# A change to a kernel

A Trainium2 kernel in raw Bass. Each change is traced through the code before it is run; then its result is given, and at the end why.

## The inputs

The reference program's inputs, by name, type and shape:

~~~text
x: float32 [3327, 256]
adj: int32 [3327, 3327]
L0_gnn_W_self: float32 [256, 256]
L0_gnn_b_self: float32 [256]
L0_gnn_W_nb: float32 [256, 256]
L0_gnn_b_nb: float32 [256]
L0_gnn_W_comb: float32 [512, 256]
L0_gnn_b_comb: float32 [256]
L0_ffn_router_w: float32 [64, 256]
L0_ffn_bias: float32 [64]
L0_ffn_shared_w_gate: float32 [2, 128, 256]
L0_ffn_shared_w_up: float32 [2, 128, 256]
L0_ffn_shared_w_down: float32 [2, 256, 128]
L0_ffn_w_gate: float32 [64, 128, 256]
L0_ffn_w_up: float32 [64, 128, 256]
L0_ffn_w_down: float32 [64, 256, 128]
L1_gnn_W: float32 [256, 256]
L1_gnn_a1: float32 [256]
L1_gnn_a2: float32 [256]
L1_ffn_gate_weight: float32 [256, 16]
L1_ffn_w1: float32 [16, 256, 256]
L1_ffn_b1: float32 [16, 256]
L1_ffn_w2: float32 [16, 256, 256]
L1_ffn_b2: float32 [16, 256]
~~~

## The kernel

This version passes the check below. Parts that the changes do not touch are left out, as marked.

~~~python
from contextlib import ExitStack
import concourse.bass as bass
from concourse import mybir
P = 128
N = 3327
D = 256
KC = D // P
T = (N + P - 1) // P
NP = T * P
PAD = N - (T - 1) * P
GT = 2
G = T // GT
GW = GT * P
EPS = 1e-5
E0, K0, SH = 64, 6, 2
CAP0 = max(1, int(N * K0 * 2.0 / E0))
B0 = (CAP0 + P - 1) // P
# ... lines 18 to 20 left out
E1 = 16
CAP1 = N // E1 * 2
B1 = (CAP1 + P - 1) // P
# ... lines 24 to 37 left out
class Chain:
    def __init__(self, eng, sem):
        self.eng, self.sem, self.n, self.loop = eng, sem, 0, None
    def inc(self, ins):
        ins.then_inc(self.sem, 1)
        self.n += 1
    def wait(self):
        if self.loop is None:
            self.eng.wait_ge(self.sem, self.n)
        else:
            i, per = self.loop
            self.eng.wait_ge(self.sem, i * per + self.n)
def pipelined(eng, n, parts, chain=None):
    late = max(off for _, off in parts)
    early = min(off for _, off in parts)
    def step(s, base=None):
        for fn, off in parts:
            k = s - off
            if base is not None:
                fn(base + k, k % 2, False)
            elif 0 <= k < n:
                fn(k, k % 2, k < 2)
    lo, hi = late + 2, n + early
    pairs = max((hi - lo) // 2, 0)
    before = 0
    for s in range(early, lo):
        before = chain.n if chain else 0
        step(s)
    if pairs > 1:
        if chain:
            per, start = chain.n - before, chain.n
        with eng.Fori(0, pairs) as i:
            if chain:
                chain.loop = (i, 2 * per)
            step(lo, base=i * 2)
            step(lo + 1, base=i * 2)
        if chain:
            assert chain.n == start + 2 * per, (chain.n, start, per)
            chain.loop = None
            chain.n = start + 2 * per * pairs
        lo += 2 * pairs
    for s in range(lo, n + late):
        step(s)
# ... lines 81 to 88 left out
def cols(k, width):
    return bass.ds(k * width, width)
def bc(ap, shape, axis):
    return ap.unsqueeze(axis).broadcast_to(shape)
def build(nc, d, out, ids, nbuf, ybuf, rbuf):
    top = ExitStack()
    with top:
        def sem(name):
            return top.enter_context(nc.semaphore(name))
        def sems(name, n):
            return [sem(f"{name}{i}") for i in range(n)]
# ... lines 100 to 102 left out
        banks = [top.enter_context(nc.psum_tensor(f"bank{i}", [P, 512], F32)) for i in range(8)]
        _ctx, sb = stage()
# ... lines 105 to 107 left out
        ones = sb("ones", [P, P], F32)
        ones16 = sb("ones16", [P, P], BF16)
        before = sb("before", [P, P], BF16)
# ... lines 111 to 128 left out
        m_ctx, sb = stage()
        M = sb("M", [P, T, NP], U8)
        lg_ctx, sb = stage()
        LG = sb("LG", [P, T, E0], F32)
        ctx, sb = stage()
# ... lines 134 to 161 left out
        ctx, sb = stage()
# ... lines 163 to 169 left out
        ex_T = [sb(f"ex_T{i}", [P, KC, S0], F32) for i in range(2)]
# ... lines 171 to 175 left out
        ctx, sb = stage()
# ... lines 177 to 181 left out
        in1, sb = stage()
# ... lines 183 to 199 left out
        in1, sb = stage()
        PB = sb("PB", [P, NP], F32)
        QB = sb("QB", [P, NP], F32)
        MM = sb("MM", [P, 6, T], F32)
        dgn = [sb(f"dgn{i}", [P, 4, P], F32) for i in range(2)]
        in2, sb = stage()
# ... lines 206 to 213 left out
        ctx, sb = stage()
# ... lines 215 to 221 left out
        LOW = sb("LOW", [P, T, E1], F32)
# ... lines 223 to 232 left out
        oh1 = [sb(f"oh1{i}", [P, E1, P], F16) for i in range(2)]
        inblock = sb("inblock", [P, T, E1, B1], F16)
        R8 = sb("R8", [P, T, E1, B1, 2], F16)
        LI = sb("LI", [P, E1, B1], F32)
        GI = sb("GI", [P, E1, B1], U32)
        SI = sb("SI", [P, E1, B1], U32)
# ... lines 239 to 245 stand in the diff
        fy = [sb(f"fy{i}", [P, B1, D], F32) for i in range(2)]
        in1.close()
        ctx.close()
        stage_end = sem("stage_end")
        dve_done, act_done, pool_done = sem("dve_done"), sem("act_done"), sem("pool_done")
        x_in, w0_in, adj_in = sem("x_in"), sem("w0_in"), sems("adj_in", 2)
        consts = sem("consts")
        var_ready, std_ready = sem("var_ready"), sem("std_ready")
        fold_done, fold_copied = sem("fold_done"), sem("fold_copied")
        xs_ready, mask_ready, agg_done, agg_read = sem("xs_ready"), sem("mask_ready"), sem("agg_done"), sem("agg_read")
        sa_ready, saT_done, saT_copied, comb_done, x1_ready = (
            sem("sa_ready"), sem("saT_done"), sem("saT_copied"), sem("comb_done"), sem("x1_ready"))
        m_kept, vr_ready, sd_ready, xn_ready, xn_out = (
            sem("m_kept"), sem("vr_ready"), sem("sd_ready"), sem("xn_ready"), sems("xn_out", 2))
        x1T_done, x1T_copied, lg_done, lg_copied, oh_made, pos_done, pos_read, rows_ready = (
            sem("x1T_done"), sem("x1T_copied"), sem("lg_done"), sem("lg_copied"), sem("oh_made"), sem("pos_done"),
            sem("pos_read"), sem("rows_ready"))
        zero_ready, zero_out, ids_out, ids_in, zrow_ready = (
            sem("zero_ready"), sem("zero_out"), sem("ids_out"), sem("ids_in"), sem("zrow_ready"))
        exp_in, exp_out = sem("exp_in"), sem("exp_out")
        w1_in, xg_in, xT_done, xT_copied = sem("w1_in"), sems("xg_in", 2), sem("xT_done"), sem("xT_copied")
        hgu_done, sg_ready, acs_ready, sd_done, sd_read = (
            sem("hgu_done"), sem("sg_ready"), sem("acs_ready"), sem("sd_done"), sem("sd_read"))
        exin, exw, exwd = sems("exin", 2), sems("exw", 2), sems("exwd", 2)
        exT_done, exT_copied, exT_mid, exgu_done, exsg_ready, exac_ready, exy_done, exy_copied = (
            sem("exT_done"), sem("exT_copied"), sem("exT_mid"), sem("exgu_done"), sem("exsg_ready"), sem("exac_ready"),
            sem("exy_done"), sem("exy_copied"))
        exy_out = sems("exy_out", 2)
        y6_in, dgc_ready = sems("y6_in", 2), sem("dgc_ready")
        w2_in, va_done, va_copied, sq_sum, bound_done, bound_ready = (
            sem("w2_in"), sem("va_done"), sem("va_copied"), sem("sq_sum"), sem("bound_done"), sem("bound_ready"))
        vc_ready, sc_ready, gx_ready, gxT_done, gxT_copied, h_done, h_copied = (
            sem("vc_ready"), sem("sc_ready"), sem("gx_ready"), sem("gxT_done"), sem("gxT_copied"), sem("h_done"),
            sem("h_copied"))
        h_ones = sem("h_ones")
        hs_done, accT_done, accT_read = sem("hs_done"), sem("accT_done"), sem("accT_read")
        dgn_ready, pb_done, pb_copied = sem("dgn_ready"), sem("pb_done"), sem("pb_copied")
        at1_ready, at2_ready, ate_ready, atp_ready, atp_used, blk_done, blk_read = (
            sem("at1_ready"), sem("at2_ready"), sem("ate_ready"), sem("atp_ready"), sem("atp_used"),
            sem("blk_done"), sem("blk_read"))
        w3_in, fxg_ready, fxT_done, fxT_copied, fl_done, fl_read = (
            sem("w3_in"), sem("fxg_ready"), sem("fxT_done"), sem("fxT_copied"), sem("fl_done"), sem("fl_read"))
        fx_kept = sem("fx_kept")
        aff_in, aff_out, xr_ready, xr_out, x3_out = (
            sem("aff_in"), sem("aff_out"), sem("xr_ready"), sem("xr_out"), sem("x3_out"))
# ... lines 291 to 297 stand in the diff
        block = top.enter_context(nc.Block())
        def end_stage(eng, k):
            eng.drain().then_inc(stage_end, 1)
            eng.wait_ge(stage_end, 5 * k)
        out_rows = out[0:(T - 1) * P, :].rearrange("(t p) d -> p t d", p=P)
        @block.sync
        def _(sp):
# ... lines 305 to 315 left out
            def store_xn(k, par, first):
                sp.wait_ge(xn_ready, k + 1)
                sp.dma_start(nbuf[cols(k, P), :], xnb[par][:, :, :].rearrange("p a b -> p (a b)")
# ... lines 319 to 321 left out
            pipelined(sp, T, [(load_adj, -2), (store_xn, 2)])
# ... lines 323 to 325 left out
            sp.dma_start(EI[:, :, :], ids.rearrange("(e p b) o -> p e (b o)", p=P, b=B0)).then_inc(ids_in, 16)
# ... lines 327 to 336 left out
            def store_expert(k, par, first):
                sp.wait_ge(exy_copied, 3 * k + 3)
                sp.dma_start(ybuf[bass.ds(k * S0, S0), :].rearrange("(p b) d -> p (b d)", p=P),
                             ex_y[par][:, :, :].rearrange("p b d -> p (b d)")).then_inc(exy_out[par], 16)
            pipelined(sp, E0, [(load_up, -1), (store_expert, 1), (load_down, -1)])
            for s in exy_out:
                sp.wait_ge(s, 16 * E0 // 2)
# ... lines 344 to 350 left out
            def load_xn(k, par, first):
                if not first:
                    sp.wait_ge(xT_done, k - 1)
                sp.dma_start(xg[par][:, :, :].rearrange("p c b -> p (c b)"), nbuf[cols(k, P), :]
                             ).then_inc(xg_in[par], 16)
            pipelined(sp, T, [(load_xn, 0)])
            end_stage(sp, 3)
            end_stage(sp, 4)
            sp.dma_start(gw[:, :, :], d["gate_w"]).then_inc(w3_in, 16)
# ... lines 360 to 377 stand in the diff
            c = Chain(pool, pool_done)
            c.inc(pool.memset(ident[:, :], 0.0))
            pool.memset(zero[:, :], 0).then_inc(zero_ready, 1)
            c.inc(pool.memset(before[:, :], 0.0))
            c.inc(pool.memset(notbefore[:, :], 1.0))
            pool.memset(ones[:, :], 1.0).then_inc(consts, 1)
            pool.memset(ones16[:, :], 1.0).then_inc(consts, 1)
            pool.memset(XS[:, :, ONE:LO], 1.0).then_inc(consts, 1)
            pool.iota(iota64[:, :], [[1, E0]], base=0, channel_multiplier=0,
# ... lines 387 to 408 left out
            pool.affine_select(out=tail[:, :], in_=tail[:, :], compare_op=ALU.is_ge, fill=SKIP, base=CAP1 - 1,
                               pattern=[[-P, B1]], channel_multiplier=-1).then_inc(consts, 1)
            pool.wait_ge(consts, 14)
            pool.wait_ge(zero_out, 16)
            for t in range(T):
                pool.wait_ge(rows_ready, t + 1)
                for k in range(K0):
                    pool.indirect_dma_start(
                        ids[:, :], bass.IndirectOffsetOnAxis(ap=DS[:, t, k:k + 1], axis=0), tokens[:, t:t + 1], None,
                        bounds_check=E0 * S0 - 1, oob_is_err=False).then_inc(ids_out, 16)
# ... lines 419 to 422 left out
            for e in range(E0):
                if e >= 2:
                    pool.wait_ge(exT_done, 3 * e - 3)
                for b in range(B0):
                    pool.indirect_dma_start(
                        ex_in[e % 2][:, b, :], None, nbuf[:, :], bass.IndirectOffsetOnAxis(ap=EI[:, e, b:b + 1], axis=0),
                        bounds_check=NP - 1, oob_is_err=False).then_inc(exin[e % 2], 16)
            end_stage(pool, 2)
            for t in range(T):
                if t >= 2:
                    pool.wait_ge(sd_done, t - 1)
                for k in range(K0):
                    pool.indirect_dma_start(
                        Y6[t % 2][:, k, :], None, ybuf[:, :], bass.IndirectOffsetOnAxis(ap=DG[:, t, k:k + 1], axis=0),
                        bounds_check=ZROW, oob_is_err=False).then_inc(y6_in[t % 2], 16)
            end_stage(pool, 3)
            end_stage(pool, 4)
# ... lines 440 to 446 stand in the diff
                        bounds_check=NP - 1, oob_is_err=False).then_inc(fx_in[e % 2], 16)
# ... lines 448 to 453 stand in the diff
                for b in range(B1):
# ... lines 455 to 462 stand in the diff
        def _(act):
            c = Chain(act, act_done)
            def norm_root(n):
                act.wait_ge(var_ready, n)
                act.activation(stat[:, 1, :], stat[:, 0, :], ACT.Sqrt).then_inc(std_ready, 1)
            norm_root(1)
            act.wait_ge(fold_done, 2)
            act.copy(WF[:, 0:KC, :].rearrange("p c n -> p (c n)"), banks[6][:, :]).then_inc(fold_copied, 1)
            act.copy(WF[:, KC:2 * KC, :].rearrange("p c n -> p (c n)"), banks[7][:, :]).then_inc(fold_copied, 1)
            def copy_saT(k, par, first):
# ... lines 473 to 475 left out
                act.copy(saT[par][:, :, :].rearrange("p a b -> p (a b)"), banks[2][:, :]).then_inc(saT_copied, 1)
            def keep_mask(k, par, first):
                act.wait_ge(mask_ready, 2 * k + 2)
                act.copy(M[:, :, cols(k, P)], mt[par][:, :, :]).then_inc(m_kept, 1)
# ... lines 480 to 482 left out
            def copy_x1T(k, par, first):
# ... lines 484 to 486 left out
                act.copy(xTb[par][:, :, :].rearrange("p a b -> p (a b)"), banks[4][:, 0:D]).then_inc(x1T_copied, 1)
            def copy_logits(k, par, first):
                act.wait_ge(lg_done, k + 1)
                if not first:
                    act.wait_ge(oh_made, k - 1)
                act.copy(lgb[par][:, :], banks[5][:, 0:E0]).then_inc(lg_copied, 1)
                act.wait_ge(lg_copied, 2 * k + 1)
                act.copy(LG[:, k, :], lgb[par][:, :]).then_inc(lg_copied, 1)
            pipelined(act, T, [(root, 2), (keep_mask, -1), (copy_saT, 1), (copy_logits, 3), (copy_x1T, 2)])
            end_stage(act, 1)
# ... lines 497 to 511 stand in the diff
                for h in range(2):
                    act.wait_ge(exgu_done, 2 * k + h + 1)
                    act.activation(ex_sg[par][:, cols(h, S0 // 2)], banks[2 + 2 * h][:, 0:S0 // 2],
                                   ACT.Silu).then_inc(exsg_ready, 1)
            def copy_exy(k, par, first):
                if not first:
                    act.wait_ge(exy_out[par], (k - par) * 8)
                for j in range(3):
                    nb = min(2, B0 - 2 * j)
# ... lines 521 to 527 stand in the diff
            act.wait_ge(bound_done, 1)
            act.activation(SC[:, 1:2], banks[5][:, 0:1], ACT.Sqrt, scale=1.02 * D).then_inc(bound_ready, 1)
            def copy_xT(k, par, first):
                act.wait_ge(xT_done, k + 1)
                if not first:
                    act.wait_ge(hgu_done, 2 * k - 2)
                act.copy(xT[par][:, :, :].rearrange("p a b -> p (a b)"), banks[0][:, 0:D]).then_inc(xT_copied, 1)
# ... lines 535 to 543 left out
            def copy_gxT(k, par, first):
# ... lines 545 to 547 left out
                act.copy(gxT[par][:, :, :].rearrange("p a b -> p (a b)"), banks[1][:, 0:D]).then_inc(gxT_copied, 1)
            def copy_h(k, par, first):
                act.wait_ge(h_done, k + 1)
                act.copy(H[:, k, 0:D], banks[6 + par][:, 0:D]).then_inc(h_copied, 1)
                act.copy(SD[:, k, :], banks[6 + par][:, D:D + 2]).then_inc(h_copied, 1)
            pipelined(act, T, [(root_c, 2), (copy_xT, -1), (silu_shared, 0), (copy_gxT, 2), (copy_h, 2)])
            end_stage(act, 3)
            def copy_pb(k):
                act.wait_ge(pb_done, k + 1)
                o, w = ABLOCKS[k // 2]
                act.copy((PB, QB)[k % 2][:, o:o + w], banks[k % 2][:, 0:w]).then_inc(pb_copied, 1)
# ... lines 559 to 561 left out
            for bi, (o, w) in enumerate(ABLOCKS):
                base = T * bi
                def attend_sum(k, par, first):
                    if not first or bi:
                        act.wait_ge(at2_ready, k + base - 1)
                    act.activation(at1[par][:, 0:w], PB[:, o:o + w], ACT.Identity,
                                   bias=dcol[:, 0, k:k + 1] if isinstance(k, int) else dcol[:, 0, bass.ds(k, 1)]
# ... lines 569 to 572 left out
                pipelined(act, T, [(attend_sum, 0), (attend_exp, 1)])
            end_stage(act, 4)
            norm_root(2)
            def copy_fxT(k, par, first):
# ... lines 577 to 579 left out
                act.copy(fxT[par][:, :, :].rearrange("p a b -> p (a b)"), banks[par][:, :]).then_inc(fxT_copied, 1)
            def keep_fx(k, par, first):
                act.wait_ge(fxg_ready, k + 1)
                act.copy(XR[:, cols(k, GT), 0:D],
                         fxg[par][:, :, :].rearrange("p (t c) b -> p t (c b)", t=GT)).then_inc(fx_kept, 1)
            pipelined(act, G, [(copy_fxT, 0), (keep_fx, 0)])
# ... lines 586 to 588 left out
            act.wait_ge(w3_in, 48)
            def gelu(k, par, first):
                if not first:
                    act.wait_ge(fy_done, 2 * k - 2)
                for h in range(KC):
                    act.wait_ge(fh_done, 2 * k + h + 1)
# ... lines 595 to 599 left out
        def _(dve):
            c = Chain(dve, dve_done)
            norms = [0]
            def layer_norm():
# ... lines 604 to 615 left out
                dve.tensor_scalar(stat[:, 0, :], stat[:, 0, :], EPS, None, ALU.add).then_inc(var_ready, 1)
# ... lines 617 to 641 left out
            dve.tensor_tensor(BF[:, :], banks[5][0:1, 0:D], bcomb[:, :], ALU.add).then_inc(fold_copied, 1)
# ... lines 643 to 650 left out
            def mean_of_neighbours(k, par, first):
# ... lines 652 to 659 left out
                dve.tensor_scalar(sa[par][:, KC:2 * KC, :].rearrange("p a b -> p (a b)"), banks[par][:, 0:D],
                                  dg[par][:, 1:2], None, ALU.mult).then_inc(sa_ready, 1)
            def residual0(k, par, first):
                dve.wait_ge(comb_done, k + 1)
                dve.scalar_tensor_tensor(X[:, k, :], banks[3][:, 0:D], 0.0, X[:, k, :], ALU.max,
                                         ALU.add).then_inc(x1_ready, 1)
# ... lines 666 to 672 left out
                dve.tensor_scalar(mv[par][:, 1:2], mv[par][:, 1:2], EPS, None, ALU.add).then_inc(vr_ready, 1)
            def norm1(k, par, first):
# ... lines 675 to 680 left out
                dve.tensor_scalar(xnb[par][:, :, :].rearrange("p a b -> p (a b)"), X[:, k, :], mv[par][:, 0:1],
                                  sd[par][:, 1:2], ALU.subtract, ALU.mult).then_inc(xn_ready, 1)
            def choose(k, par, first):
# ... lines 684 to 693 left out
                dve.tensor_tensor(OH[par][:, :, :], iota64[:, :].unsqueeze(1).broadcast_to([P, K0, E0]),
                                  ix8b[par][:, 0:K0].unsqueeze(2).broadcast_to([P, K0, E0]),
                                  ALU.is_equal).then_inc(oh_made, 1)
            def assign(k, par, first):
                dve.wait_ge(pos_done, k + 1)
                dve.tensor_tensor(OHP[:, :, :], OH[par][:, :, :],
                                  banks[6][:, 0:E0].unsqueeze(1).broadcast_to([P, K0, E0]), ALU.mult).then_inc(pos_read, 1)
                dve.wait_ge(pos_read, k + 1)
                c.inc(dve.tensor_reduce(r6[:, 0, :], OHP[:, :, :], AX, ALU.add))
                c.wait()
                c.inc(dve.tensor_scalar(VAL[:, k, :], r6[:, 0, :], float(CAP0), None, ALU.is_lt))
                c.inc(dve.scalar_tensor_tensor(r6[:, 1, :], ix8b[par][:, 0:K0], float(S0), r6[:, 0, :], ALU.mult, ALU.add))
                c.wait()
                c.inc(dve.tensor_scalar(r6[:, 2, :], VAL[:, k, :], -SKIP, SKIP, ALU.mult, ALU.add))
                c.inc(dve.scalar_tensor_tensor(r6[:, 3, :], r6[:, 1, :], -float(ZROW), VAL[:, k, :], ALU.add, ALU.mult))
                c.wait()
                dve.tensor_tensor(DS[:, k, :], r6[:, 1, :], r6[:, 2, :], ALU.add).then_inc(rows_ready, 1)
                c.inc(dve.tensor_scalar(DG[:, k, :], r6[:, 3, :], float(ZROW), None, ALU.add))
            pipelined(dve, T, [(mean_of_neighbours, 1), (residual0, 2), (masks, -1), (norm1, 2), (choose, 4),
                               (assign, 5)], c)
            end_stage(dve, 1)
            dve.tensor_tensor(EXs[:, :, :], LG[:, :, :], MX8[:, :, 0:1].broadcast_to([P, T, E0]),
                              ALU.subtract).then_inc(exp_in, 1)
            dve.tensor_tensor(EX6[:, :, :], MX8[:, :, 0:K0], MX8[:, :, 0:1].broadcast_to([P, T, K0]),
                              ALU.subtract).then_inc(exp_in, 1)
            dve.wait_ge(exp_out, 2)
            c.inc(dve.tensor_reduce(stat[:, 0, :], EXs[:, :, :], AX, ALU.add))
            c.inc(dve.tensor_reduce(stat[:, 1, :], EX6[:, :, :], AX, ALU.add))
            c.wait()
            c.inc(dve.scalar_tensor_tensor(stat[:, 0, :], stat[:, 0, :], 1e-9, stat[:, 1, :], ALU.mult, ALU.add))
# ... lines 724 to 726 left out
            c.inc(dve.tensor_tensor(G6[:, :, :], EX6[:, :, :], bc(stat[:, 1, :], [P, T, K0], 2), ALU.mult))
            def copy_exT1(k, par, first):
                if not first:
                    dve.wait_ge(exgu_done, 2 * k - 2)
                dve.wait_ge(exT_done, 3 * k + 2)
                dve.tensor_copy(ex_T[par][:, :, 2 * P:4 * P],
                                banks[(par + 1) % 2][:, :].rearrange("p (c n) -> p c n", c=KC)).then_inc(exT_mid, 1)
            def gate_expert(k, par, first):
                if not first:
                    dve.wait_ge(exy_done, 3 * k - 3)
                for h in range(2):
# ... lines 738 to 744 stand in the diff
            dve.wait_ge(va_copied, 1)
            dve.wait_ge(h_ones, 1)
            c.inc(dve.tensor_tensor(SC[:, 4:6], W2[:, :, D + 1], W2[:, :, D + 1], ALU.mult))
            c.inc(dve.tensor_scalar(H[:, T - 1, D:HW], H[:, T - 1, D:HW], padm[:, 0:1], None, ALU.mult))
            c.wait()
            dve.tensor_tensor(SC[:, 6:7], SC[:, 4:5], SC[:, 5:6], ALU.add).then_inc(sq_sum, 1)
            dve.wait_ge(bound_ready, 1)
            def gate_shared(k, par, first):
                if not first:
                    dve.wait_ge(sd_done, k - 1)
                for s in range(SH):
                    dve.wait_ge(sg_ready, 2 * k + s + 1)
                    dve.scalar_tensor_tensor(acs[par][:, s, :], banks[2 + s][:, P:2 * P], 1.0 / SH, sgs[par][:, s, :],
                                             ALU.mult, ALU.mult).then_inc(acs_ready, 1)
            def diagonal(k, par, first):
                if not first:
                    dve.wait_ge(sd_done, k - 1)
                dve.tensor_tensor(dgc[par][:, :, :], bc(ident[:, :], [P, K0, P], 1), bc(G6[:, k, :], [P, K0, P], 2),
                                  ALU.mult).then_inc(dgc_ready, 1)
            def add_ffn(k, par, first):
                dve.wait_ge(sd_done, k + 1)
                dve.tensor_tensor(X[:, k, :], banks[4 + par][:, 0:D], X[:, k, :], ALU.add).then_inc(sd_read, 1)
# ... lines 767 to 773 left out
                dve.tensor_scalar(mvc[par][:, 1:2], mvc[par][:, 1:2], EPS, None, ALU.add).then_inc(vc_ready, 1)
            def norm2(k, par, first):
# ... lines 776 to 780 left out
                dve.tensor_scalar(gx[par][:, :, :].rearrange("p a b -> p (a b)"), X[:, k, :], mvc[par][:, 0:1],
                                  sdc[par][:, 1:2], ALU.subtract, ALU.mult).then_inc(gx_ready, 1)
            def best(k, par, first):
                dve.wait_ge(h_copied, 2 * k + 2)
                c.inc(dve.tensor_scalar(dcol[:, 2, bass.ds(k, 1)], SD[:, k, 1:2], SC[:, 1:2], 1.0, ALU.add, ALU.add))
                c.wait()
                c.inc(dve.scalar_tensor_tensor(acc[:, :], M[:, k, :], dcol[:, 2, bass.ds(k, 1)], acc[:, :], ALU.mult,
                                               ALU.max))
            pipelined(dve, T, [(norm2, 2), (gate_shared, 0), (diagonal, 0), (best, 3), (add_ffn, 1)], c)
            c.inc(dve.tensor_copy(dcol[:, 0, :], SD[:, :, 1]))
            c.inc(dve.tensor_scalar(dcol[:, 1, :], SD[:, :, 1], ALPHA, None, ALU.mult))
# ... lines 792 to 794 left out
            for j, (o, w) in enumerate(ABLOCKS):
                dve.wait_ge(accT_done, j + 1)
                ins = dve.tensor_reduce(MM[:, 0, o // P:(o + w) // P],
                                        banks[j % 2][:, 0:w].rearrange("p (a b) -> p a b", b=P), AX, ALU.max)
                ins.then_inc(accT_read, 1)
            dve.wait_ge(accT_read, len(ABLOCKS))
            c.inc(dve.tensor_scalar(MM[:, 1, :], MM[:, 0, :], SC[:, 1:2], -1.0, ALU.subtract, ALU.add))
            c.wait()
            c.inc(dve.tensor_tensor(MM[:, 1, :], MM[:, 1, :], SD[:, :, 0], ALU.add))
            c.wait()
            c.inc(dve.scalar_tensor_tensor(MM[:, 2, :], MM[:, 1, :], ALPHA, MM[:, 1, :], ALU.mult, ALU.max))
            c.wait()
            c.inc(dve.tensor_tensor(MM[:, 3, :], SD[:, :, 0], MM[:, 2, :], ALU.subtract))
            c.inc(dve.scalar_tensor_tensor(MM[:, 4, :], SD[:, :, 0], ALPHA, MM[:, 2, :], ALU.mult, ALU.subtract))
            c.wait()
            for k in range(2 * len(ABLOCKS)):
# ... lines 811 to 813 left out
                for q in range(w // P):
                    ins = dve.tensor_scalar(dgn[k % 2][:, q, :], ident[:, :],
# ... lines 816 to 818 left out
                ins.then_inc(dgn_ready, 1)
            dve.wait_ge(pb_copied, 2 * len(ABLOCKS))
            for bi, (o, w) in enumerate(ABLOCKS):
# ... lines 822 to 829 left out
                def attend_mask(k, par, first):
# ... lines 831 to 833 left out
                    dve.scalar_tensor_tensor(atp[par][:, 0:w], at2[par][:, 0:w], 1.0, M[:, k, o:o + w], ALU.min,
                                             ALU.mult).then_inc(atp_ready, 1)
                pipelined(dve, T, [(attend_max, 0), (attend_mask, 1)])
                dve.wait_ge(blk_done, bi + 1)
                for q in range(w // P):
                    t = o // P + q
                    src = banks[4 * (bi % 2) + q]
                    nb = num[q % 2]
# ... lines 842 to 884 left out
            def two_bits(i):
# ... lines 886 to 902 left out
                c.inc(dve.tensor_tensor(stepi[:, :], stepf[:, 0, :], stepf[:, 2, :], ALU.add))
# ... lines 904 to 915 left out
            c.inc(dve.tensor_tensor(SL[:, :, :], SL[:, :, :], bc(banks[7][:, 0:E1], [P, T, E1], 1), ALU.add))
            c.wait()
            c.inc(dve.scalar_tensor_tensor(SL[:, :, :], SL[:, :, :], float(CAP1), S16[:, :, :], ALU.is_lt, ALU.mult))
            c.wait()
            dve.tensor_tensor(S16[:, :, :], A16[:, :, :], SL[:, :, :], ALU.add).then_inc(sel1_ready, 1)
            dve.wait_ge(sel1_done, 2)
            c.inc(dve.scalar_tensor_tensor(SL[:, :, :].rearrange("p t e -> p (t e)"), banks[6][:, 0:w], 1.0,
                                           S16[:, :, :].rearrange("p t e -> p (t e)"), ALU.add, ALU.mult))
            c.wait()
            c.inc(dve.tensor_scalar(SLI[:, :, :], SL[:, :, :], -1.0, None, ALU.add))
# ... lines 926 to 933 left out
            c.inc(dve.tensor_tensor(inblock[:, :, :, :].rearrange("p t e b -> p (t e) b"),
                                    bc(HB[:, :, :].rearrange("p t e -> p (t e)"), [P, w, B1], 2),
                                    bc(slots16[:, 0:B1], [P, w, B1], 1), ALU.is_equal))
            c.wait()
            c.inc(dve.tensor_tensor(R8[:, :, :, :, 0].rearrange("p t e b -> p t (e b)"),
                                    inblock[:, :, :, :].rearrange("p t e b -> p t (e b)"),
                                    bc(tokp[:, :, 0], [P, T, E1 * B1], 2), ALU.mult))
            c.inc(dve.tensor_tensor(R8[:, :, :, :, 1].rearrange("p t e b -> p t (e b)"),
                                    inblock[:, :, :, :].rearrange("p t e b -> p t (e b)"),
                                    bc(tokp[:, :, 1], [P, T, E1 * B1], 2), ALU.mult))
            c.wait()
            def one_hot(t, par, first):
                if not first:
                    dve.wait_ge(oh_used, t - 1)
                for e in range(E1):
                    ins = dve.tensor_scalar(oh1[par][:, e, :], slots16[:, 0:P], LOW[:, t, e:e + 1], None, ALU.is_equal)
                ins.then_inc(oh_ready, 1)
            pipelined(dve, T, [(one_hot, 0)])
            dve.wait_ge(lt_done, 1)
            LT = banks[4][:, 0:E1 * B1 * 2].rearrange("p (e b n) -> p e b n", e=E1, b=B1)
            c.inc(dve.tensor_scalar(LI[:, :, :], LT[:, :, :, 0], float(P), None, ALU.mult))
            c.wait()
            c.inc(dve.tensor_tensor(LI[:, :, :], LI[:, :, :], LT[:, :, :, 1], ALU.add))
            c.wait()
            c.inc(dve.tensor_copy(GI[:, :, :], LI[:, :, :]))
            c.inc(dve.tensor_tensor(SI[:, :, :], LI[:, :, :], bc(tail[:, :], [P, E1, B1], 1), ALU.add))
            end_stage(dve, 5)
            def copy_fT(k, par, first):
                if not first:
                    dve.wait_ge(fh_done, 2 * k - 2)
                for j in range(2):
# ... lines 965 to 981 stand in the diff
            pe.wait_ge(consts, 14)
            pe.wait_ge(w0_in, 128)
            for which, (wT, bank) in enumerate(((WselfT, banks[6]), (WnbT, banks[7]))):
                for dc in range(KC):
                    for mc in range(KC):
                        mm = pe.matmul(bank[:, cols(dc, D)], wT[:, mc, cols(dc, P)], Wc[which][:, mc, :],
                                       start=(mc == 0), stop=(mc == KC - 1))
# ... lines 989 to 996 left out
            def aggregate(k, par, first, half):
# ... lines 998 to 1001 left out
                for j in range(half * HT, (half + 1) * HT):
                    halves = ((D + 1, HI), (D, LO)) if j == 0 else ((D, LO), (D + 1, HI))
                    for n, (w, o) in enumerate(halves):
                        mm = pe.matmul(banks[par][:, 0:w], mt[par][:, j, :], XS[:, j, o:o + w],
                                       start=(j == 0 and n == 0), stop=(j == T - 1 and n == 1), skip_group_check=True)
                if half == 1:
                    mm.then_inc(agg_done, 1)
            def turn0(k, par, first):
# ... lines 1010 to 1012 left out
                for j in range(2 * KC):
                    mm = pe.transpose(banks[2][:, cols(j, P)], sa[par][:, j, :], ident[:, :])
                mm.then_inc(saT_done, 1)
            def combine(k, par, first):
# ... lines 1017 to 1021 left out
                pe.matmul(banks[3][:, 0:D], ones[0:1, :], BF[:, :], start=False, stop=True).then_inc(comb_done, 1)
            def turn1(k, par, first):
# ... lines 1024 to 1026 left out
                for ch in range(KC):
                    mm = pe.transpose(banks[4][:, cols(ch, P)], xnb[par][:, ch, :], ident[:, :])
                mm.then_inc(x1T_done, 1)
            def logits(k, par, first):
# ... lines 1031 to 1033 left out
                for ch in range(KC):
                    pe.matmul(banks[5][:, 0:E0], xTb[par][:, ch, :], rw[:, ch, :], start=(ch == 0), stop=False)
                pe.matmul(banks[5][:, 0:E0], ones[0:1, :], rb[:, :], start=False, stop=True).then_inc(lg_done, 1)
            def count(k, par, first):
                pe.wait_ge(oh_made, k + 1)
                start = isinstance(k, int) and k == 0
                if not start:
                    pe.wait_ge(pos_read, k)
                    for j in range(K0):
                        pe.matmul(banks[6][:, 0:E0], notbefore[:, :], OH[1 - par][:, j, :], start=False, stop=False,
                                  skip_group_check=True)
                for j in range(K0):
                    mm = pe.matmul(banks[6][:, 0:E0], before[:, :], OH[par][:, j, :], start=(start and j == 0),
                                   stop=(j == K0 - 1), skip_group_check=True)
                mm.then_inc(pos_done, 1)
            pipelined(pe, T, [(lambda k, par, first: aggregate(k, par, first, 0), 0), (turn0, 1), (logits, 3),
# ... lines 1050 to 1052 left out
            def turn_tiles(src, bank):
                for ch in range(KC):
                    for u in range(GT):
                        mm = pe.transpose(banks[bank][:, cols(ch * GT + u, P)], src[:, u * KC + ch, :], ident[:, :])
                return mm
            def turn_group(src, ready, done, read, k, par, first):
                pe.wait_ge(ready, k + 1)
# ... lines 1060 to 1068 stand in the diff
                    elif not (isinstance(k, int) and k == 0):
                        pe.wait_ge((exT_mid, exT_copied)[j], k if j == 0 else 2 * k)
                    for ch in range(KC):
                        for u in range(nb):
                            mm = pe.transpose(banks[(par + j) % 2][:, cols(ch * nb + u, P)],
                                              ex_in[par][:, 2 * j + u, cols(ch, P)], ident[:, :])
                    mm.then_inc(exT_done, 1)
            def up_expert(k, par, first):
                pe.wait_ge(exw[par], (k - par) * 8 + 16)
                pe.wait_ge(exT_copied, 2 * k + 2)
                pe.wait_ge(exT_mid, k + 1)
                for h in range(2):
                    if not (isinstance(k, int) and k < 1):
                        pe.wait_ge(exac_ready, 2 * k - 1 + h)
                    for gu in range(2):
                        for ch in range(KC):
                            mm = pe.matmul(banks[2 + 2 * h + gu][:, 0:S0 // 2], ex_w[par][:, gu * KC + ch, :],
                                           ex_T[par][:, ch, cols(h, S0 // 2)], start=(ch == 0), stop=(ch == KC - 1))
                    mm.then_inc(exgu_done, 1)
            def down_expert(k, par, first):
                pe.wait_ge(exwd[par], (k - par) * 8 + 16)
                pe.wait_ge(exac_ready, 2 * k + 2)
                for j in range(3):
                    if not (isinstance(k, int) and k == 0 and j < 2):
                        pe.wait_ge(exy_copied, 3 * k + j - 1)
                    for u in range(min(2, B0 - 2 * j)):
                        mm = pe.matmul(banks[6 + (par + j) % 2][:, cols(u, D)],
# ... lines 1096 to 1102 stand in the diff
                for oc in range(KC):
                    mm = pe.matmul(banks[7][:, cols(dc, 2)], Wn[:, oc, cols(dc, P)], a12[:, oc, :],
                                   start=(oc == 0), stop=(oc == KC - 1))
            mm.then_inc(va_done, 1)
            pe.wait_ge(sq_sum, 1)
            pe.matmul(banks[5][:, 0:1], ones[:, :], SC[:, 6:7], start=True, stop=True).then_inc(bound_done, 1)
            pe.wait_ge(bound_ready, 1)
            pe.wait_ge(w1_in, 32)
            def turn_shared(k, par, first):
# ... lines 1112 to 1114 left out
                for ch in range(KC):
                    mm = pe.transpose(banks[0][:, cols(ch, P)], xg[par][:, ch, :], ident[:, :])
                mm.then_inc(xT_done, 1)
            def shared(k, par, first):
                pe.wait_ge(xT_copied, k + 1)
                for s in range(SH):
                    if not (isinstance(k, int) and k < 1):
                        pe.wait_ge(acs_ready, 2 * k - 1 + s)
                    for gu in range(2):
                        for ch in range(KC):
                            mm = pe.matmul(banks[2 + s][:, cols(gu, P)], sgu[:, s, gu, ch, :], xT[par][:, ch, :],
                                           start=(ch == 0), stop=(ch == KC - 1), skip_group_check=True)
# ... lines 1127 to 1139 left out
            def turn2(k, par, first):
# ... lines 1141 to 1143 left out
                for ch in range(KC):
                    mm = pe.transpose(banks[1][:, cols(ch, P)], gx[par][:, ch, :], ident[:, :])
# ... lines 1146 to 1154 left out
            pipelined(pe, T, [(turn_shared, -1), (shared, 0), (turn2, 2), (sum_up, 1), (features, 2)])
            end_stage(pe, 3)
            for j in range(T):
                mm = pe.matmul(banks[7][:, 0:D + 2], ones[:, :], H[:, j, 0:D + 2], start=(j == 0), stop=(j == T - 1))
            mm.then_inc(hs_done, 1)
            for j, (o, w) in enumerate(ABLOCKS):
                if j >= 2:
                    pe.wait_ge(accT_read, j - 1)
                for q in range(w // P):
                    mm = pe.transpose(banks[j % 2][:, cols(q, P)], acc[:, o + q * P:o + (q + 1) * P], ident[:, :])
# ... lines 1165 to 1175 left out
            for bi, (o, w) in enumerate(ABLOCKS):
                if bi >= 2:
                    pe.wait_ge(blk_read, bi - 1)
                def attend(k, par, first):
                    pe.wait_ge(atp_ready, k + T * bi + 1)
                    for q in range(w // P):
                        mm = pe.matmul(banks[4 * (bi % 2) + q][:, 0:D + 1], atp[par][:, cols(q, P)], H[:, k, 0:D + 1],
                                       start=(isinstance(k, int) and k == 0), stop=(isinstance(k, int) and k == T - 1),
                                       skip_group_check=True)
# ... lines 1185 to 1189 left out
            pe.wait_ge(w3_in, 48)
            def turn3(k, par, first):
                turn_group(fxg, fxg_ready, fxT_done, fxT_copied, k, par, first)
            def gates(k, par, first):
# ... lines 1194 to 1196 left out
                for u in range(GT):
                    for ch in range(KC):
                        mm = pe.matmul(banks[2 + par][:, cols(u, E1)], fxT[par][:, ch, cols(u, P)], gw[:, ch, :],
                                       start=(ch == 0), stop=(ch == KC - 1), skip_group_check=True)
                mm.then_inc(fl_done, 1)
            pipelined(pe, G, [(turn3, -1), (gates, 0)])
# ... lines 1203 to 1209 left out
            def prefix(bank):
                pe.matmul(bank[:, 0:E1], before[:, :], S16[:, 0, :], start=True, stop=True, skip_group_check=True)
                pe.matmul(bank[:, E1:T * E1], before[:, :], S16[:, 1:T, :].rearrange("p t e -> p (t e)"),
                          start=True, stop=False, skip_group_check=True)
                for t in range(T - 2, -1, -1):
                    mm = pe.matmul(bank[:, (t + 1) * E1:T * E1].rearrange("p (t e) -> p t e", e=E1), ones16[:, :],
                                   bc(S16[:, t, :], [P, T - 1 - t, E1], 1), start=False, stop=(t == 0),
                                   skip_group_check=True)
# ... lines 1218 to 1224 left out
            def place(t, par, first):
                pe.wait_ge(oh_ready, t + 1)
                for e in range(E1):
                    mm = pe.matmul(banks[4][:, cols(e, 2 * B1)], oh1[par][:, e, :],
                                   R8[:, t, e, :, :].rearrange("p b n -> p (b n)"),
                                   start=(isinstance(t, int) and t == 0 and e == 0), stop=False,
                                   skip_group_check=True)
                mm.then_inc(oh_used, 1)
            pipelined(pe, T, [(place, 0)])
            pe.drain().then_inc(lt_done, 1)
            end_stage(pe, 5)
            pe.wait_ge(w3_in, 48)
            def turn_rows(k, par, first):
                pe.wait_ge(fx_in[par], (k - par) * (8 * B1) + 16 * B1)
                for j in range(2):
                    if not (isinstance(k, int) and k < 1):
                        pe.wait_ge(fT_read, 2 * k + j - 1)
                    for ch in range(KC):
                        for u in range(2):
                            mm = pe.transpose(banks[j][:, cols(ch * 2 + u, P)], fx[par][:, 2 * j + u, cols(ch, P)],
                                              ident[:, :])
                    mm.then_inc(fT_done, 1)
            def hidden(k, par, first):
                pe.wait_ge(fw_in[par], (k - par) * 8 + 16)
                pe.wait_ge(fT_read, 2 * k + 2)
                for h in range(KC):
                    if not (isinstance(k, int) and k < 1):
                        pe.wait_ge(fh_ready, 2 * k - 1 + h)
                    for ch in range(KC):
                        mm = pe.matmul(banks[2 + h][:, :], w12[par][:, ch, cols(h, P)], fT[par][:, ch, :],
                                       start=(ch == 0), stop=(ch == KC - 1))
                    mm.then_inc(fh_done, 1)
            def outputs(k, par, first):
# ... lines 1258 to 1272 stand in the diff
    import concourse.bacc as bacc
    from concourse.bass_utils import run_bass_kernel_spmd
    def arr(name):
        return np.asarray(inputs[name])
    def kmaj(w):
        return w.reshape(-1, P, w.shape[1]).transpose(1, 0, 2)
    g0, f0, g1, f1 = "L0_gnn_", "L0_ffn_", "L1_gnn_", "L1_ffn_"
# ... lines 1280 to 1285 left out
    arrays = {
# ... lines 1287 to 1294 left out
        "router_b": arr(f0 + "bias").reshape(1, E0),
# ... lines 1296 to 1303 left out
        "experts1": np.concatenate([two(arr(f1 + "w1")), two(arr(f1 + "w2"))], 2),
        "b1": arr(f1 + "b1").reshape(E1, KC, P).transpose(2, 0, 1),
        "b2": arr(f1 + "b2").reshape(1, E1, D),
# ... lines 1307 to 1314 left out
    ids = nc.dram_tensor("ids", (E0 * S0, 1), U32, kind="Internal").ap()
    nbuf = nc.dram_tensor("nbuf", (NP, D), F32, kind="Internal").ap()
    ybuf = nc.dram_tensor("ybuf", (E0 * S0 + 1, D), F32, kind="Internal").ap()
# ... lines 1318 to 1320 left out
~~~

## The check

Each version is built for the chip and then run in the instruction-level simulator with its race detector on. The run must end, and the outputs must be finite and agree with the reference within bounds. A version can fail by a data race, a semaphore race, a deadlock, NaN or inf, wrong values, a read of memory that it has not written, or a refusal by the build. The simulator fills memory that was never written with NaN and refuses most reads of bytes that still belong to an earlier tile.

## Change 1, to the kernel above

~~~diff
--- before.py
+++ after.py
@@ -239,7 +239,8 @@
         in1, sb = stage()
         w12 = [sb(f"w12{i}", [P, 2 * KC, D], F32) for i in range(2)]
         b1c = sb("b1c", [P, E1, KC], F32)
-        b2r = sb("b2r", [1, E1, D], F32)
+        b2b = sb("b2b", [P, E1, D], F32)
+        gcol = [sb(f"gcol{i}", [P, B1], F32) for i in range(2)]
         fx = [sb(f"fx{i}", [P, B1, XW], F32) for i in range(2)]
         fT = [sb(f"fT{i}", [P, KC, S1], F32) for i in range(2)]
         fh = [sb(f"fh{i}", [P, KC, S1], F32) for i in range(2)]
@@ -291,7 +292,7 @@
         cmp_ready, cnt_done, sel1_ready, sel1_done = (
             sem("cmp_ready"), sem("cnt_done"), sem("sel1_ready"), sem("sel1_done"))
         oh_ready, oh_used, lt_done = sem("oh_ready"), sem("oh_used"), sem("lt_done")
-        fw_in, fx_in = sems("fw_in", 2), sems("fx_in", 2)
+        fw_in, fv_in, fx_in, g_kept = sems("fw_in", 2), sems("fv_in", 2), sems("fx_in", 2), sem("g_kept")
         fT_done, fT_read, fh_done, fh_ready, fy_done, fy_ready = (
             sem("fT_done"), sem("fT_read"), sem("fh_done"), sem("fh_ready"), sem("fy_done"), sem("fy_ready"))
         y_out = sem("y_out")
@@ -360,18 +361,22 @@
             sp.dma_start(out_rows, X[:, 0:T - 1, :]).then_inc(x3_out, 16)
             sp.dma_start(out[(T - 1) * P:N, :], X[0:PAD, T - 1, :]).then_inc(x3_out, 16)
             sp.dma_start(b1c[:, :, :], d["b1"]).then_inc(w3_in, 16)
-            sp.dma_start(b2r[:, :, :], d["b2"]).then_inc(w3_in, 16)
+            sp.dma_start(b2b[:, :, :], d["b2"].broadcast_to([P, E1, D])).then_inc(w3_in, 16)
             sp.wait_ge(fx_kept, G)
             sp.wait_ge(xr_ready, 1)
             sp.dma_start(rbuf.rearrange("(t p) d -> p t d", p=P), XR[:, :, :]).then_inc(xr_out, 16)
             sp.wait_ge(x3_out, 32)
             sp.wait_ge(xr_out, 16)
             end_stage(sp, 5)
-            def load_w1(k, par, first):
+            def load_hidden(k, par, first):
+                if not first:
+                    sp.wait_ge(fh_done, 2 * k - 2)
+                sp.dma_start(w12[par][:, 0:KC, :], d["experts1"][k, :, 0:KC, :]).then_inc(fw_in[par], 16)
+            def load_outputs(k, par, first):
                 if not first:
                     sp.wait_ge(fy_done, 2 * k - 2)
-                sp.dma_start(w12[par][:, :, :], d["experts1"][k, :, :, :]).then_inc(fw_in[par], 16)
-            pipelined(sp, E1, [(load_w1, 0)])
+                sp.dma_start(w12[par][:, KC:2 * KC, :], d["experts1"][k, :, KC:2 * KC, :]).then_inc(fv_in[par], 16)
+            pipelined(sp, E1, [(load_hidden, -1), (load_outputs, -1)])
             end_stage(sp, 6)
         @block.gpsimd
         def _(pool):
@@ -440,7 +445,8 @@
             end_stage(pool, 5)
             def gather(e):
                 if e >= 2:
-                    pool.wait_ge(fy_ready, e - 1)
+                    pool.wait_ge(fT_done, 2 * e - 2)
+                    pool.wait_ge(g_kept, e - 1)
                 for b in range(B1):
                     pool.indirect_dma_start(
                         fx[e % 2][:, b, :], None, rbuf[:, :], bass.IndirectOffsetOnAxis(ap=GI[:, e, b:b + 1], axis=0),
@@ -448,6 +454,8 @@
             gather(0)
             gather(1)
             for e in range(E1):
+                if e + 2 < E1:
+                    gather(e + 2)
                 pool.wait_ge(fy_ready, e + 1)
                 if e:
                     pool.wait_ge(y_out, 16 * B1 * e)
@@ -455,8 +463,6 @@
                     pool.indirect_dma_start(
                         out[:, :], bass.IndirectOffsetOnAxis(ap=SI[:, e, b:b + 1], axis=0), fy[e % 2][:, b, :], None,
                         bounds_check=N - 1, oob_is_err=False, compute_op=ALU.add).then_inc(y_out, 16)
-                if e + 2 < E1:
-                    gather(e + 2)
             pool.wait_ge(y_out, 16 * B1 * E1)
             end_stage(pool, 6)
         @block.scalar
@@ -497,15 +503,14 @@
             act.wait_ge(exp_in, 2)
             act.activation(EXs[:, :, :], EXs[:, :, :], ACT.Exp).then_inc(exp_out, 1)
             act.activation(EX6[:, :, :], EX6[:, :, :], ACT.Exp).then_inc(exp_out, 1)
-            def copy_exT(k, par, first):
-                if not first:
+            def copy_exT(k, par, first, j):
+                if j == 0 and not first:
                     act.wait_ge(exgu_done, 2 * k - 2)
-                for j in (0, 2):
-                    nb = min(2, B0 - 2 * j)
-                    act.wait_ge(exT_done, 3 * k + j + 1)
-                    act.copy(ex_T[par][:, :, 2 * j * P:(2 * j + nb) * P],
-                             banks[(par + j) % 2][:, 0:KC * nb * P].rearrange("p (c n) -> p c n", c=KC)
-                             ).then_inc(exT_copied, 1)
+                nb = min(2, B0 - 2 * j)
+                act.wait_ge(exT_done, 3 * k + j + 1)
+                act.copy(ex_T[par][:, :, 2 * j * P:(2 * j + nb) * P],
+                         banks[(par + j) % 2][:, 0:KC * nb * P].rearrange("p (c n) -> p c n", c=KC)
+                         ).then_inc(exT_copied, 1)
             def silu_expert(k, par, first):
                 if not first:
                     act.wait_ge(exac_ready, 2 * k - 2)
@@ -521,7 +526,8 @@
                     act.wait_ge(exy_done, 3 * k + j + 1)
                     act.copy(ex_y[par][:, 2 * j:2 * j + nb, :].rearrange("p b d -> p (b d)"),
                              banks[6 + (par + j) % 2][:, 0:nb * D]).then_inc(exy_copied, 1)
-            pipelined(act, E0, [(silu_expert, 0), (copy_exy, 1), (copy_exT, -1)])
+            pipelined(act, E0, [(lambda k, par, first: copy_exT(k, par, first, 0), -1), (silu_expert, 0),
+                                (lambda k, par, first: copy_exT(k, par, first, 2), -1), (copy_exy, 1)])
             end_stage(act, 2)
             act.wait_ge(va_done, 1)
             act.copy(W2[:, :, D:D + 2], banks[7][:, 0:2 * KC].rearrange("p (c n) -> p c n", c=KC)).then_inc(va_copied, 1)
@@ -738,7 +744,7 @@
                     dve.wait_ge(exsg_ready, 2 * k + h + 1)
                     dve.tensor_tensor(ex_ac[par][:, cols(h, S0 // 2)], banks[3 + 2 * h][:, 0:S0 // 2],
                                       ex_sg[par][:, cols(h, S0 // 2)], ALU.mult).then_inc(exac_ready, 1)
-            pipelined(dve, E0, [(gate_expert, 0), (copy_exT1, -1)])
+            pipelined(dve, E0, [(copy_exT1, -1), (gate_expert, 0)])
             end_stage(dve, 2)
             dve.memset(H[:, :, D:HW], 1.0).then_inc(h_ones, 1)
             c.inc(dve.memset(acc[:, :], 0.0))
@@ -965,17 +971,28 @@
                     dve.wait_ge(fT_done, 2 * k + j + 1)
                     dve.tensor_copy(fT[par][:, :, cols(j, 2 * P)],
                                     banks[j][:, :].rearrange("p (c n) -> p c n", c=KC)).then_inc(fT_read, 1)
+            def keep_gates(k, par, first):
+                dve.wait_ge(fx_in[par], (k - par) * (8 * B1) + 16 * B1)
+                if not first:
+                    dve.wait_ge(fy_ready, k - 1)
+                dve.tensor_scalar(gcol[par][:, :], fx[par][:, :, bass.ds(k + D, 1)].rearrange("p b o -> p (b o)"), 1.0,
+                                  None, ALU.mult).then_inc(g_kept, 1)
             def weigh(k, par, first):
                 if not first:
                     dve.wait_ge(y_out, (k - 1) * (16 * B1))
+                for j in range(B1 // 2):
+                    dve.wait_ge(fy_done, 2 * k + j + 1)
+                    c.inc(dve.tensor_tensor(fy[par][:, 2 * j:2 * j + 2, :],
+                                            banks[4 + 2 * par + j][:, :].rearrange("p (b d) -> p b d", b=2),
+                                            b2b[:, bass.ds(k, 1), :].broadcast_to([P, 2, D]), ALU.add))
+                c.wait()
+                dve.wait_ge(g_kept, k + 1)
                 for b in range(B1):
-                    dve.wait_ge(fy_done, 2 * k + b // 2 + 1)
-                    ins = dve.tensor_scalar(fy[par][:, b, :], banks[4 + 2 * par + b // 2][:, cols(b % 2, D)],
-                                            fx[par][:, b, bass.ds(k + D, 1)], None, ALU.mult)
+                    ins = dve.tensor_scalar(fy[par][:, b, :], fy[par][:, b, :], gcol[par][:, b:b + 1], None, ALU.mult)
                     if b < B1 - 1:
                         c.inc(ins)
                 ins.then_inc(fy_ready, 1)
-            pipelined(dve, E1, [(copy_fT, 0), (weigh, 0)], c)
+            pipelined(dve, E1, [(copy_fT, -1), (weigh, 1), (keep_gates, -1)], c)
             end_stage(dve, 6)
         @block.tensor
         def _(pe):
@@ -1060,9 +1077,10 @@
                 if not first:
                     pe.wait_ge(read, k - 1)
                 turn_tiles(src[par], par).then_inc(done, 1)
-            def turn_expert(k, par, first):
-                pe.wait_ge(exin[par], (k - par) * (8 * B0) + 16 * B0)
-                for j in range(3):
+            def turn_expert(k, par, first, parts):
+                if parts[0] == 0:
+                    pe.wait_ge(exin[par], (k - par) * (8 * B0) + 16 * B0)
+                for j in parts:
                     nb = min(2, B0 - 2 * j)
                     if j == 2:
                         pe.wait_ge(exT_copied, 2 * k + 1)
@@ -1096,7 +1114,8 @@
                                        ex_ac[par][:, cols(2 * j + u, P)], ex_wd[par][:, :],
                                        start=True, stop=True)
                     mm.then_inc(exy_done, 1)
-            pipelined(pe, E0, [(up_expert, 0), (down_expert, 1), (turn_expert, -1)])
+            pipelined(pe, E0, [(lambda k, par, first: turn_expert(k, par, first, (0, 1)), -1), (up_expert, 0),
+                               (lambda k, par, first: turn_expert(k, par, first, (2,)), -1), (down_expert, 1)])
             end_stage(pe, 2)
             pe.wait_ge(w2_in, 48)
             for dc in range(KC):
@@ -1258,15 +1277,15 @@
                 pe.wait_ge(fh_ready, 2 * k + 2)
                 if not first:
                     pe.wait_ge(fy_ready, k - 1)
+                pe.wait_ge(fv_in[par], (k - par) * 8 + 16)
                 for b in range(B1):
                     for h in range(KC):
-                        pe.matmul(banks[4 + 2 * par + b // 2][:, cols(b % 2, D)], fh[par][:, h, cols(b, P)],
-                                  w12[par][:, KC + h, :], start=(h == 0), stop=False, skip_group_check=True)
-                    mm = pe.matmul(banks[4 + 2 * par + b // 2][:, cols(b % 2, D)], ones[0:1, :], b2r[:, k, :],
-                                   start=False, stop=True, skip_group_check=True)
+                        mm = pe.matmul(banks[4 + 2 * par + b // 2][:, cols(b % 2, D)], fh[par][:, h, cols(b, P)],
+                                       w12[par][:, KC + h, :], start=(h == 0), stop=(h == KC - 1),
+                                       skip_group_check=True)
                     if b % 2:
                         mm.then_inc(fy_done, 1)
-            pipelined(pe, E1, [(turn_rows, 0), (hidden, 0), (outputs, 0)])
+            pipelined(pe, E1, [(turn_rows, -1), (hidden, 0), (outputs, 1)])
             end_stage(pe, 6)
 def kernel(**inputs):
     import numpy as np
~~~

### Trace

1. Hunks in order.
 - Tiles: `b2r` [1,E1,D] becomes `b2b` [P,E1,D], and `gcol` (2 x [P,B1]) is new.
 - Semaphores `fv_in` (2) and `g_kept` are new.
 - SP: `b2` is loaded broadcast. `load_w1` splits into `load_hidden` and `load_outputs`, both at -1.
 - Pool: `gather(e)` waits on `fT_done` and `g_kept`, and `gather(e + 2)` moves before the scatter.
 - ACT: `copy_exT` is split by `j` around `silu_expert`.
 - DVE: layer-0 parts are reordered, `keep_gates` is new, `weigh` is rewritten at offset 1, `copy_fT` moves to -1.
 - PE: `turn_expert` is split into (0,1) and (2,). `outputs` waits on `fv_in`, drops the bias matmul and moves to 1; `turn_rows` moves to -1.

2. Constants: CAP0 = 623, B0 = 5, S0 = 640; CAP1 = 414, B1 = 4; T = 26.
 `b2r` was 16*256*4 = 16384 bytes per partition, reserved on all partitions even for a one-row tile. `b2b` reserves the same, and `gcol` adds 32 bytes of data. Growth is tiny.

3. `b2b` is written in stage 5, now on all partitions. Could it strike another live tile? It sits at the old offset after `b1c`, where the old load already wrote partition 0 in that stage. Any full-height tile overlapping it would have met that old write. The tiles after it shift slightly and are first written after `end_stage(sp, 5)`.
 The three `w3_in` loads still total 48. DVE reads `b2b` only after `fy_done`, which PE raises after `pe.wait_ge(w3_in, 48)`, so the load is ordered before the read. A DMA source may repeat, so the zero step is legal.

4. SP loads. Both offsets are -1: the prologue does k = 0, 1, and the loop covers k = 2..15 in 7 pairs.
 `load_hidden(2)` waits `fh_done` 2, which is both halves of `hidden(0)`. `load_outputs(2)` waits `fy_done` 2, which is b = 1 and b = 3 of `outputs(0)`. At k = 15 each waits 28, meaning expert 13.
 `hidden(k)` waits `fw_in[par]` at (k-par)*8+16: k = 0 gives 16, k = 2 gives 32, k = 15 gives 128. `fv_in` counts alike. Each next increment is issued only after the consumer passed its wait, so two loads never share a pending count.

5. Gather. `gather(2)` waits `fT_done` 2 (`turn_rows(0)` complete) and `g_kept` 1 (`keep_gates(0)` complete). The removed `fy_ready` wait protected the gate column for `weigh`; `weigh` now reads `gcol`, so `fx` has just those two readers. `gather(15)` waits 28 and 14, meaning expert 13.
 `fx_in[par]` thresholds are 64, 64, 128, and so on, with four increments of 16 per expert. Both waiters have passed before the next gather adds to it.

6. `gcol` and `fy`. `keep_gates(k)` waits `fy_ready` k-1, so `weigh(k-2)` is complete. In DVE step s the order is `copy_fT(s+1)`, `weigh(s-1)`, `keep_gates(s+1)`; the wait is on s, supplied by the `weigh(s-1)` just before it.
 `weigh(k)` waits `y_out` (k-1)*64, so scatter k-2 no longer reads `fy[par]`. It adds two [P,2,256] blocks, each with one PSUM input and one SBUF input, which is legal. `c.wait()` covers the in-place multiply, and `dve.wait_ge(g_kept, k + 1)` covers `gcol`.
 The last multiply raises `fy_ready`. Earlier ones use `dve_done`, and the VectorE queue is strict FIFO by the Trainium skill's PSUM page. FIFO there names order rather than completion, so is block 0 written when Pool reads? The VectorE page says that the next op does not start until the pipe empties, except one not held. These four share start quadrants, so that does not settle it alone. Yet one datapath streams each [P,256] op in turn, and the increment pattern on `ins` is unaltered by the diff. No new exposure arises.

7. Chain count. Prologue s = -1..2, with `weigh(1)` in the last step: two adds plus three multiplies, per = 5. The loop covers s = 3..14, two steps a trip, 10 increments, and the assertion holds. `c.wait` inside the loop is i*10 plus its local count, correct. Steps 15 and 16 finish k = 14, 15.

8. PE stage 6: step s runs `turn_rows(s+1)`, `hidden(s)`, `outputs(s-1)`. Is there a cycle?
 - `turn_rows(s+1)` needs `fT_read` 2s+1+j from `copy_fT(s)`, DVE step s-1. It also needs `gather(s+1)`, which follows scatter s-2, hence `weigh(s-2)` in DVE step s-1 and `outputs(s-2)` in PE step s-1.
 - `hidden(s)` needs `fh_ready` 2s-1+h from gelu s-1, which needs `fy_done` for expert s-3, earlier still.
 - `outputs(s-1)` needs `fy_ready` s-2, `weigh(s-3)`.
 - `load_hidden(s)` sits behind `load_outputs(s-1)`, needing `outputs(s-3)`.
 Every need points backwards. Gelu's own pipeline line is left out.

9. PSUM in `outputs`: banks 4+2*par and 5+2*par. Reuse waits for `weigh(k-2)`; DVE reads bank j only after `fy_done` 2k+j+1, while PE writes the other bank. Start and stop now span h = 0..1. The second half's start clears bits of a finished group, not data. The result is (y + b2)*gate, as before.

10. Layer 0. PE step s: turn (0,1) of s+1, `up(s)`, turn (2) of s+1, `down(s-1)`.
 At k = 1, j = 0 uses bank 1 and waits `exT_mid` 1 (expert 0's j = 1 read). j = 1 uses bank 0 and waits `exT_copied` 2 (both expert 0 copies). j = 2 waits `exT_copied` 3, its own j = 0 copy. `exT_done` still rises in order 3k+1..3k+3.
 ACT step s: j0(s+1), silu(s), j2(s+1), exy(s-1). j0 needs `exgu_done` 2s, `up(s-1)`. silu needs `up(s)`, j2 needs turn (2), exy needs `down(s-1)`, in PE's own order. `down` j = 2 waits 3k+1, its own j = 0 copy, which ACT reaches after j2. The j = 2 copy's dropped `exgu_done` wait is met by j = 0 on the same engine. DVE's copy(s+1) before gate(s) needs only `up(s-1)` and turn (0,1). At the end, k = 63 turns in step 62 and drains in step 64.

11. New operand: `fx[par][:, :, bass.ds(k + D, 1)].rearrange("p b o -> p (b o)")`. Does merging a stride-XW dim with a size-1 dim build? The result is a plain [P,4] strided operand, legal on VectorE. Only the rearrange helper's handling is unseen. `b2b[:, bass.ds(k, 1), :].broadcast_to([P, 2, D])` resembles the `MX8[:, :, 0:1]` use.

12. Weighing: no race, cycle or count error emerged. The riskiest new access is the early gather into `fx`, closed by `pool.wait_ge(fT_done, 2 * e - 2)` and `pool.wait_ge(g_kept, e - 1)`. The remaining doubt is the rearrange. The forecast is that the version will pass.

Verdict before the run: it passes the check (chance of passing: 87 in 100).

### Result

The version passed the check.

## Why change 1 passed

A near version deadlocked:

~~~text
DeadlockException: Deadlock detected!
simulate(): machine quiescent with 8 timeline(s) still parked — deadlock:
  Core 0: DVE waits for an instruction of its own.
  The program has branches, so an instruction said to be still to come may never run.
  Core 0: DVE is stuck at I-6610 (TensorScalarPtr, kernel.py:976): fy_ready (Sem230) is 0 and must be >= 1. DVE I-6620 (TensorScalarPtr, kernel.py:989) would add 1, but comes 7 instructions after this wait, on the same engine; 5 more instructions would add to it.
[cut]
~~~

From that version to this one:

~~~diff
--- before.py
+++ after.py
@@ -972,4 +972,6 @@
                     dve.tensor_copy(fT[par][:, :, cols(j, 2 * P)],
                                     banks[j][:, :].rearrange("p (c n) -> p c n", c=KC)).then_inc(fT_read, 1)
+            def keep_gates(k, par, first):
+                dve.wait_ge(fx_in[par], (k - par) * (8 * B1) + 16 * B1)
                 if not first:
                     dve.wait_ge(fy_ready, k - 1)
@@ -991,5 +993,5 @@
                         c.inc(ins)
                 ins.then_inc(fy_ready, 1)
-            pipelined(dve, E1, [(copy_fT, -1), (weigh, 1)], c)
+            pipelined(dve, E1, [(copy_fT, -1), (weigh, 1), (keep_gates, -1)], c)
             end_stage(dve, 6)
         @block.tensor
~~~

Capturing the gate columns could most easily have broken on DVE. `keep_gates(k)` waits `fy_ready` at `k - 1`, and DVE itself raises that semaphore at the end of `weigh`. The order inside one step keeps it right: `pipelined(dve, E1, [(copy_fT, -1), (weigh, 1), (keep_gates, -1)], c)`. Step s runs `copy_fT(s+1)`, `weigh(s-1)`, `keep_gates(s+1)`. The last needs `fy_ready` at s, and `weigh(s-1)` just before it brings the count to s. The first such wait is `keep_gates(2)` in step 1, after `weigh(0)`.

The near version lacked `def keep_gates` and its place in the list, so the same wait stood inside `copy_fT`, ahead of `weigh`. In step 1 it needed 1 while `weigh(0)` came later on the same queue. The message says so: `fy_ready` "is 0 and must be >= 1", and I-6620 "comes 7 instructions after this wait, on the same engine". Its "5 more" also fits: the printed program holds six such increments, two before the loop, two in it and two after.

The deciding rule, that an engine cannot pass a wait met only by its own later instruction, comes from the message; the PSUM page's strict FIFO for VectorE agrees.

On a chip. No chip run of this version is shown, and a pass in the simulator leaves that open.

The trace in hindsight. The forecast was right. Step 6 decided it: it set the order `copy_fT(s+1)`, `weigh(s-1)`, `keep_gates(s+1)` and found the wait on s "supplied by the `weigh(s-1)` just before it". Step 12 named the early gather as riskiest; the near run shows that the DVE order was the nearer hazard. The pass settles step 11's doubt about the `rearrange` for the build, and step 6's question about block 0 for the simulator only. Step 8 rested on gelu's left-out pipeline line and said so. Step 3's offsets assumed the allocator's order.

To carry over. When a software-pipelined part gains a wait on a semaphore that its own engine raises in another part, check for the first non-exempt k that the raising part stands earlier in the same step or in an earlier step.
